# A change to a kernel

A Trainium2 kernel in raw Bass. Each change is traced through the code before it is run; then its result is given, and at the end why.

## The inputs

The reference program's inputs, by name, type and shape:

~~~text
x: float32 [64, 64, 128]
ctx_1024: float32 [64, 64, 128]
mask_1x1xSx1024_fk0: float32 [1, 1, 64, 128]
g_xattn: float32 [2]
g_ffn: float32 [2]
L0_xattn_positional_encoding: float32 [128, 128]
L0_xattn_content_bias: float32 [16, 8]
L0_xattn_position_bias: float32 [16, 8]
L0_xattn_Wq: float32 [128, 16, 8]
L0_xattn_Wkc: float32 [128, 16, 8]
L0_xattn_Wkp: float32 [128, 16, 8]
L0_xattn_Wv: float32 [128, 16, 8]
L0_xattn_Wo: float32 [16, 8, 128]
L0_ffn_W1: float32 [512, 128]
L0_ffn_b1: float32 [512]
L0_ffn_W2: float32 [128, 512]
L0_ffn_b2: float32 [128]
L0_ffn_scale: float32 []
L1_xattn_Wq: float32 [128, 128]
L1_xattn_Wk: float32 [128, 128]
L1_xattn_Wv: float32 [128, 128]
L1_xattn_Wo: float32 [128, 128]
L1_xattn_pre_g: float32 [128]
L1_xattn_pre_b: float32 [128]
L1_xattn_ln_g: float32 [128]
L1_xattn_ln_b: float32 [128]
L1_ffn_Wr: float32 [128, 8]
L1_ffn_br: float32 [8]
L1_ffn_W1: float32 [8, 128, 512]
L1_ffn_b1: float32 [8, 512]
L1_ffn_W2: float32 [8, 512, 128]
L1_ffn_b2: float32 [8, 128]
~~~

## The kernel

This version passes the check below. Parts that the changes do not touch are left out, as marked.

~~~python
from contextlib import ExitStack
import numpy as np
import concourse.bass as bass
from concourse import mybir
F32 = mybir.dt.float32
BF16 = mybir.dt.bfloat16
F32R = mybir.dt.float32r
U32 = mybir.dt.uint32
ALU = mybir.AluOpType
ACT = mybir.ActivationFunctionType
AX = mybir.AxisListType.X
P = 128
NSEQ, SEQ, D = 64, 64, 128
TILES = NSEQ * SEQ // P
GROUPS, GT = 8, 4
GN = NSEQ // GROUPS
GTOK = GT * P
NEG_INF = -1.0e9
EPS = 1e-5
H0, S0 = 16, 8
KEYS = 2 * SEQ
BLK = 16
NBLK = NSEQ // BLK
SCALE0 = 1.0 / float(np.sqrt(S0))
PARTS = 3
Q_PARTS = (0, 1, 2, 0, 1, 0)
K_PARTS = (0, 0, 0, 1, 1, 2)
WIN = SEQ - 1 + KEYS + 1
REV = KEYS + 1
H1, S1 = 8, 16
SCALE1 = 1.0 / float(np.sqrt(D))
CLIP = 10000.0
HID = 512
HC = HID // P
NE = 8
def layout(widths):
    at, out = 0, {}
    for name, w in widths:
        out[name] = (at, at + w)
        at += w
    return out, at
CONSTS, CONST_W = layout([
# ... lines 43 to 45 left out
PARAMS, PARAM_W = layout([
# ... lines 47 to 53 left out
    def put(name, a):
        c[:a.shape[0], CONSTS[name][0]:CONSTS[name][0] + a.shape[1]] = a
# ... lines 56 to 76 left out
    def __init__(self, eng, sem):
        self.eng, self.sem, self.base, self.it, self.per, self.k = eng, sem, 0, 0, 0, 0
    def enter(self, it, per):
        self.base, self.it, self.per, self.k = self.base + self.k, it, per, 0
    def leave(self, rounds):
        assert self.k == self.per, (self.k, self.per)
        self.base, self.it, self.per, self.k = self.base + rounds * self.per, 0, 0, 0
    def step(self, ins):
        self.k += 1
        ins.then_inc(self.sem, 1)
        self.eng.wait_ge(self.sem, self.base + self.it * self.per + self.k)
def flamingo_kernel(nc, x, ctx_in, mask, consts, params, weights0, weights1, w1e, w2e, b2e,
                    q_scratch, k_scratch, kp_scratch, ot_scratch, st_scratch, out):
    with ExitStack() as ctx:
        def sb(name, shape, dt=F32, stack=ctx):
            return stack.enter_context(nc.sbuf_tensor(name, shape, dt))
        def sem(name):
            return ctx.enter_context(nc.semaphore(name))
        psum = ctx.enter_context(nc.psum_tensor("psum", [P, 8, 512], F32))
        X = sb("X", [P, GROUPS, GTOK])
        C = sb("C", [P, GROUPS, GTOK])
        CST = sb("CST", [P, CONST_W])
        PRM = sb("PRM", [P, PARAM_W])
# ... lines 100 to 110 left out
        def cst(name, rows=P):
            return CST[0:rows, CONSTS[name][0]:CONSTS[name][1]]
        def prm(name, k=None):
            a, b = PARAMS[name]
            return PRM[:, a:b] if k is None else PRM[:, a + k:a + k + 1]
        def wt1(name):
            return WT1[:, WEIGHTS1[name][0]:WEIGHTS1[name][1]]
        ident = cst("ident")
        passed = sem("passed")
        def carry(eng):
            eng.sem_inc(passed, 1)
        def ln_stats(dve, count, src, ready):
            for t in range(GT):
                ins = dve.bn_stats(stats[:, t, :], src[:, t, :])
                if t == GT - 1:
                    count.step(ins)
            carry(dve)
            for t in range(GT):
                ins = dve.bn_aggr(moments[:, t, :], stats[:, t, :])
            ins.then_inc(ready, 1)
        def ln_rstd(pool, count, done):
            count.step(pool.tensor_tensor(rstd[:, :], moments[:, :, 1], eps_tile[:, :], ALU.add))
            pool.tensor_tensor(rstd[:, :], rstd[:, :], neg_half[:, :], ALU.pow).then_inc(done, 1)
        def ln_apply(dve, dst, src):
            for t in range(GT):
                ins = dve.tensor_scalar(dst[:, t, :], src[:, t, :], moments[:, t, 0:1], rstd[:, t:t + 1],
                                        ALU.subtract, ALU.mult)
            return ins
        def tiles(ap):
            return ap.rearrange("p (t c) -> p t c", t=GT)
# ... lines 141 to 143 left out
        att_ctx = ExitStack()
        UTOK = BLK * SEQ
        q_stack = [sb(f"q_stack{b}", [P, UTOK], BF16, att_ctx) for b in range(3)]
        q_content = [sb(f"q_content{b}", [P, UTOK], BF16, att_ctx) for b in range(3)]
        k_stack = [sb(f"k_stack{b}", [P, BLK * KEYS], BF16, att_ctx) for b in range(3)]
        same_block = sb("same_block", [32 * PARTS, 32], BF16, att_ctx)
        ones_rows = sb("ones_rows", [32 * PARTS, P], BF16, att_ctx)
        mask_sb = sb("mask_sb", [P, KEYS], stack=att_ctx)
        neg_mask = sb("neg_mask", [P, KEYS], stack=att_ctx)
        mask_first = sb("mask_first", [P, KEYS], BF16, att_ctx)
        mask_rest = sb("mask_rest", [P, KEYS], stack=att_ctx)
        mask_second = sb("mask_second", [P, KEYS], BF16, att_ctx)
        mask_parts = sb("mask_parts", [P, KEYS], BF16, att_ctx)
        tokens2 = sb("tokens2", [P, UTOK], BF16, att_ctx)
        proj_ctx = ExitStack()
        WT0 = sb("WT0", [P, WEIGHT0_W], stack=proj_ctx)
        c_now = sb("c_now", [P, GT, D], stack=proj_ctx)
        refT = sb("refT", [P, GN, KEYS], stack=proj_ctx)
        qz = sb("qz", [P, GTOK], stack=proj_ctx)
        qr = sb("qr", [P, GTOK], stack=proj_ctx)
        kr = sb("kr", [P, 2 * GTOK], stack=proj_ctx)
        q_part = [sb(f"q_part{b}", [P, PARTS, GTOK], BF16, proj_ctx) for b in range(2)]
        k_part = [sb(f"k_part{b}", [P, PARTS, 2 * GTOK], BF16, proj_ctx) for b in range(2)]
        peT = sb("peT", [P, KEYS], stack=proj_ctx)
        kpT = sb("kpT", [P, KEYS], stack=proj_ctx)
        kp_r = sb("kp_r", [P, KEYS], stack=proj_ctx)
        kp_part = sb("kp_part", [P, PARTS, KEYS], BF16, proj_ctx)
        bias_rows = sb("bias_rows", [P, H0], stack=proj_ctx)
        bias_diff = sb("bias_diff", [P, 1], stack=proj_ctx)
        bp = sb("bp", [H0, KEYS], stack=proj_ctx)
        bp_part = sb("bp_part", [H0, PARTS, KEYS], BF16, proj_ctx)
        def wt0(name):
            return WT0[:, WEIGHTS0[name][0]:WEIGHTS0[name][1]]
        loaded = sem("loaded")
        x_loaded = [sem(f"x_loaded{n}") for n in range(3)]
        mask_loaded = sem("mask_loaded")
        mask_ready = sem("mask_ready")
        stack_set = sem("stack_set")
# ... lines 182 to 215 left out
        q_stored = [sem(f"q_stored{b}") for b in range(2)]
        k_stored = [sem(f"k_stored{b}") for b in range(2)]
        gates_ready = sem("gates_ready")
        def passed_since(eng, sem, value):
            if not isinstance(value, int) or value > 0:
                eng.wait_ge(sem, value)
        def wait_x(eng, g):
            if isinstance(g, int) and g <= 2:
                eng.wait_ge(x_loaded[g], 32 if g < 2 else 32 * (GROUPS - 2))
        def over_groups(eng, body, count=None):
            for g in range(2):
                body(g, g % 2, g // 2)
            with eng.Fori(1, GROUPS // 2 - 1) as i:
                if count:
                    count.enter(i - 1, 2)
                for b in range(2):
                    body(2 * i + b, b, i)
                if count:
                    count.leave(GROUPS // 2 - 2)
            for g in range(GROUPS - 2, GROUPS):
                body(g, g % 2, g // 2)
        def has_next(g):
            return not isinstance(g, int) or g + 1 < GROUPS
        T_x, T_c, Q_ps = psum[:, 0, :], psum[:, 1, :], psum[:, 2, :]
        K_ps, V_ps = psum[:, 3:5, :], psum[:, 5:7, :]
        with nc.Block() as block:
            @block.sync
            def _(sp):
                sp.dma_start(PRM[:, :], params).then_inc(loaded, 16)
                sp.dma_start(CST[:, :], consts).then_inc(loaded, 16)
                sp.dma_start(WT0[:, :], weights0).then_inc(loaded, 16)
                for m in range(2):
                    sp.dma_start(mask_sb[64 * m:64 * m + 64, :], mask).then_inc(mask_loaded, 16)
                xv = x.rearrange("(g t m) s d -> (m s) g t d", t=GT, m=2)
                cv = ctx_in.rearrange("(g t m) s d -> (m s) g t d", t=GT, m=2)
                for g in range(GROUPS):
                    sp.dma_start(tiles(X[:, g, :]), xv[:, g]).then_inc(x_loaded[min(g, 2)], 16)
                    sp.dma_start(tiles(C[:, g, :]), cv[:, g]).then_inc(x_loaded[min(g, 2)], 16)
                sp.dma_start(WT1[:, :], weights1).then_inc(loaded1, 16)
                sp.wait_ge(kp_split, 1)
                sp.dma_start(kp_scratch.rearrange("a p r -> p a r"), kp_part[:, :, :]).then_inc(kp_stored, 16)
                sp.wait_ge(kp_stored, 16)
                sp.wait_ge(stack_zero, 1)
                kv = kp_scratch.rearrange("a (h s) r -> a s h r", s=S0)
                for half, at in ((0, 0), (64, REV)):
                    w = min(KEYS, WIN - at)
                    for row, part in enumerate(K_PARTS):
                        sp.dma_start(kp_stack[half + row:half + 48:len(K_PARTS), :, at:at + w],
                                     kv[part, :, :, 0:w]).then_inc(kp_stacked, 16)
                    for part in range(PARTS):
                        sp.dma_start(kp_stack[half + 48 + part:half + 49 + part, :, at:at + w],
                                     bp_part[:, part, 0:w]).then_inc(kp_stacked, 16)
                def store(scratch, part, parts, g, done):
                    at = 0
                    while at < len(parts):
                        n = at + 1
                        step = parts[n] - parts[at] if n < len(parts) and parts[n] - parts[at] in (0, 1) else None
                        while n < len(parts) and parts[n] - parts[n - 1] == step:
                            n += 1
                        src = part[:, parts[at]:parts[at] + n - at, :] if step else \
                            part[:, parts[at]:parts[at] + 1, :].broadcast_to([P, n - at, part.shape[2]])
                        sp.dma_start(scratch[:, :, at:n, g, :].rearrange("h s c t -> (h s) c t"), src)\
                          .then_inc(done, 16)
                        at = n
                def body(g, b, before):
                    sp.wait_ge(q_third, g + 1)
                    store(q_scratch, q_part[b], Q_PARTS, g, q_stored[b])
                    sp.wait_ge(k_third, g + 1)
                    store(k_scratch, k_part[b], K_PARTS, g, k_stored[b])
                over_groups(sp, body)
                for b in range(2):
                    sp.wait_ge(q_stored[b], 48 * (GROUPS // 2))
                    sp.wait_ge(k_stored[b], 48 * (GROUPS // 2))
                sp.wait_ge(kp_stacked, 16 * 18)
                sp.wait_ge(loaded1, 16)
            @block.gpsimd
            def _(pool):
                count = Count(pool, pool_p)
                pool.memset(neg_half[:, :], -0.5).then_inc(half_set, 1)
                pool.memset(eps_tile[:, :], EPS).then_inc(half_set, 1)
                for b in range(3):
                    pool.memset(q_content[b][0:64, :], 0.0).then_inc(stack_set, 1)
                pool.wait_ge(half_set, 2)
                pool.memset(kp_stack[:, :, :], 0.0).then_inc(stack_zero, 1)
                for b in range(3):
                    pool.memset(k_stack[b][0:64, :], 0.0).then_inc(stack_set, 1)
                def front(g):
                    pool.wait_ge(stats_p, g + 1)
                    ln_rstd(pool, count, rstd_p)
                    passed_since(pool, turned_p, 2 * g)
                    wait_x(pool, g)
                    carry(pool)
                    pool.tensor_copy(c_now[:, :, :], tiles(C[:, g, :])).then_inc(c_staged, 1)
                def body(g, b, before):
                    if has_next(g):
                        front(g + 1)
                    pool.wait_ge(q_second, g + 1)
                    pool.tensor_tensor(q_part[b][:, 2, :], qr[:, :], q_part[b][:, 1, :], ALU.subtract)\
                        .then_inc(q_third, 1)
                    pool.wait_ge(k_second, g + 1)
                    pool.tensor_tensor(k_part[b][:, 2, :], kr[:, :], k_part[b][:, 1, :], ALU.subtract)\
                        .then_inc(k_third, 1)
                front(0)
                over_groups(pool, body, count)
            @block.scalar
            def _(act):
                act.wait_ge(loaded, 48)
                act.activation(tanh_x[:, :], prm("g_xattn"), ACT.Tanh).then_inc(gates_ready, 1)
                act.activation(tanh_f[:, :], prm("g_ffn"), ACT.Tanh).then_inc(gates_ready, 1)
                for b in range(3):
                    act.activation(q_content[b][64:P, :].rearrange("p (n i) -> p n i", n=BLK),
                                   cst("same_token")[64:P, :].rearrange("p (o i) -> p o i", o=1)
                                   .broadcast_to([64, BLK, SEQ]), ACT.Copy).then_inc(stack_set, 1)
                act.activation(tokens2[:, :].rearrange("p (i n) -> p i n", n=BLK),
                               cst("same_token").rearrange("p (i o) -> p i o", o=1).broadcast_to([P, SEQ, BLK]),
                               ACT.Copy).then_inc(stack_set, 1)
                def front(g):
                    act.wait_ge(turned_p, 2 * g + 2)
                    passed_since(act, v_done, g)
                    act.activation(refT[:, :, 0:SEQ], T_c.rearrange("p (n i) -> p n i", n=GN), ACT.Copy)\
                        .then_inc(refc_ready, 1)
                def body(g, b, before):
                    act.wait_ge(qz_ready, g + 1)
                    passed_since(act, q_stored[b], 48 * before)
                    act.activation(q_part[b][:, 0, :], qz[:, :], ACT.Copy).then_inc(q_first, 1)
                    act.wait_ge(k_done, g + 1)
                    passed_since(act, k_stored[b], 48 * before)
                    act.activation(k_part[b][:, 0, :], K_ps.rearrange("p a b -> p (a b)"), ACT.Copy)\
                        .then_inc(k_first, 1)
                    act.wait_ge(qr_ready, g + 1)
                    act.activation(q_part[b][:, 1, :], qr[:, :], ACT.Copy).then_inc(q_second, 1)
                    if has_next(g):
                        front(g + 1)
                    act.wait_ge(kr_ready, g + 1)
                    act.activation(k_part[b][:, 1, :], kr[:, :], ACT.Copy).then_inc(k_second, 1)
                front(0)
                over_groups(act, body)
            @block.vector
            def _(dve):
# ... lines 355 to 364 left out
                def split(src, rest, part):
                    count.step(dve.tensor_copy(part[:, 0, :], src))
                    count.step(dve.tensor_tensor(rest, src, part[:, 0, :], ALU.subtract))
                    count.step(dve.tensor_copy(part[:, 1, :], rest))
                    return dve.tensor_tensor(part[:, 2, :], rest, part[:, 1, :], ALU.subtract)
                count.step(split(kpT[:, :], kp_r[:, :], kp_part))
                dve.wait_ge(bp_done, 1)
                count.step(dve.tensor_copy(bp[:, :], Q_ps[0:H0, 0:KEYS]))
                split(bp[:, :], kp_r[0:H0, :], bp_part).then_inc(kp_split, 1)
                for b in range(3):
                    dve.tensor_copy(q_stack[b][:, :], cst("bias_on").broadcast_to([P, UTOK])).then_inc(stack_set, 1)
                dve.memset(ones_rows[:, :], 1.0)
                count.step(dve.tensor_copy(same_block[:, :], cst("same_block", 32 * PARTS)))
# ... lines 378 to 388 left out
                def norm_stats(g):
                    wait_x(dve, g)
                    ln_stats(dve, count, tiles(X[:, g, :]), stats_p)
                def norm(g):
                    dve.wait_ge(stats_p, g + 1)
                    dve.wait_ge(rstd_p, g + 1)
                    passed_since(dve, turned_p, 2 * g)
                    ln_apply(dve, xn, tiles(X[:, g, :])).then_inc(xn_p, 1)
                def front(g):
                    dve.wait_ge(turned_p, 2 * g + 1)
                    passed_since(dve, v_done, g)
                    dve.tensor_copy(refT[:, :, SEQ:KEYS], T_x.rearrange("p (n i) -> p n i", n=GN))\
                       .then_inc(refx_ready, 1)
                def body(g, b, before):
                    if has_next(g):
                        carry(dve)
                        norm_stats(g + 1)
                    dve.wait_ge(q_done, g + 1)
                    passed_since(dve, q_first, g)
                    dve.tensor_scalar(qz[:, :], Q_ps, prm("cb"), SCALE0, ALU.add, ALU.mult)\
                       .then_inc(qz_ready, 1)
                    if has_next(g):
                        norm(g + 1)
                    dve.wait_ge(q_first, g + 1)
                    passed_since(dve, q_third, g)
                    dve.tensor_tensor(qr[:, :], qz[:, :], q_part[b][:, 0, :], ALU.subtract).then_inc(qr_ready, 1)
                    dve.wait_ge(k_first, g + 1)
                    passed_since(dve, k_third, g)
                    dve.tensor_tensor(kr[:, :], K_ps.rearrange("p a b -> p (a b)"), k_part[b][:, 0, :],
                                      ALU.subtract).then_inc(kr_ready, 1)
                    if has_next(g):
                        front(g + 1)
                    dve.wait_ge(v_done, g + 1)
                    dve.tensor_copy(
                        V_all[:, :, :, :].rearrange("p (g n) h s -> p g (n h s)", n=GN)[:, g, :],
                        V_ps.rearrange("p a c -> p (a c)")).then_inc(v_kept, 1)
# ... lines 425 to 429 left out
            def _(pe):
                pe.wait_ge(loaded, 48)
                pe.transpose(T_x[:, 0:P], wt0("pe"), ident).then_inc(pe_turned, 1)
                pe.wait_ge(peT_ready, 1)
                pe.matmul(T_c[:, 0:P], wt0("wkp"), peT[:, :], start=True, stop=True).then_inc(kp_done, 1)
                pe.wait_ge(kpT_ready, 1)
                pe.wait_ge(bias_ready, 1)
                pe.matmul(Q_ps[0:H0, 0:KEYS], bias_rows[:, :], kpT[:, :], start=True, stop=True)\
                  .then_inc(bp_done, 1)
                pe.wait_ge(kp_split, 1)
                def front(g):
                    pe.wait_ge(xn_p, g + 1)
                    passed_since(pe, refx_ready, g)
                    for t in range(GT):
                        mm = pe.transpose(T_x[:, t * P:(t + 1) * P], xn[:, t, :], ident)
                    mm.then_inc(turned_p, 1)
                    passed_since(pe, refc_ready, g)
                    pe.wait_ge(c_staged, g + 1)
                    for t in range(GT):
                        mm = pe.transpose(T_c[:, t * P:(t + 1) * P], c_now[:, t, :], ident)
                    mm.then_inc(turned_p, 1)
                def body(g, b, before):
                    pe.wait_ge(refx_ready, g + 1)
                    passed_since(pe, qz_ready, g)
                    pe.matmul(Q_ps, wt0("wq"), refT[:, :, SEQ:KEYS], start=True, stop=True).then_inc(q_done, 1)
                    pe.wait_ge(refc_ready, g + 1)
                    passed_since(pe, kr_ready, g)
                    for a in range(2):
                        mm = pe.matmul(K_ps[:, a, :], wt0("wkc"), refT[:, a * 4:a * 4 + 4, :],
                                       start=True, stop=True)
                    mm.then_inc(k_done, 1)
                    passed_since(pe, v_kept, g)
                    for n in range(GN):
                        mm = pe.matmul(V_ps[:, n // 4, (n % 4) * P:(n % 4 + 1) * P], refT[:, n, :],
                                       wt0("wv"), start=True, stop=True)
                    mm.then_inc(v_done, 1)
                    if has_next(g):
                        front(g + 1)
                front(0)
                over_groups(pe, body)
        proj_ctx.close()
        UNITS = H0 * NBLK
        ROUND = 3 * NBLK
        ROUNDS = UNITS // ROUND
        window = [sb(f"window{b}", [P, WIN], BF16, att_ctx) for b in range(3)]
        probs = [sb(f"probs{b}", [P, UTOK], stack=att_ctx) for b in range(2)]
        max_rows = [sb(f"max_rows{b}", [32 * PARTS, UTOK], BF16, att_ctx) for b in range(2)]
        max_quads = [sb(f"max_quads{b}", [P, 32], stack=att_ctx) for b in range(2)]
        neg_max = sb("neg_max", [32, 32], stack=att_ctx)
        max_rest = sb("max_rest", [32, 32], stack=att_ctx)
        max_mid = sb("max_mid", [32, 32], BF16, att_ctx)
        max_part = sb("max_part", [32 * PARTS, 32], BF16, att_ctx)
        v_now = [sb(f"v_now{b}", [P, BLK, 2 * S0], stack=att_ctx) for b in range(2)]
        o_sum = [sb(f"o_sum{b}", [P, UTOK], stack=att_ctx) for b in range(2)]
        unit_loaded = [sem(f"unit_loaded{b}") for b in range(3)]
        window_ready = sem("window_ready")
        scored = sem("scored")
        quads_ready = sem("quads_ready")
        quads_turned = sem("quads_turned")
        max_ready = sem("max_ready")
        rows_ready = sem("rows_ready")
        shifted = sem("shifted")
        exp_done = sem("exp_done")
        values_done = sem("values_done")
        dve_a = sem("dve_a")
        v_staged = sem("v_staged")
        o_copied = sem("o_copied")
        o_moved = [sem(f"o_moved{b}") for b in range(2)]
        S_ps = [psum[:, 2 * b:2 * b + 2, :] for b in range(3)]
        R_ps = psum[0:32, 6, 0:P]
        o_rows = [slice(32 * (b + 1), 32 * (b + 1) + 2 * S0) for b in range(2)]
        O_ps = [psum[o_rows[b], 6:8, :] for b in range(2)]
        qv = q_scratch.rearrange("h s c g t -> h (s c) (g t)")
        kv = k_scratch.rearrange("h s c g t -> h (s c) (g t)")
        def is_unit(it, k):
            return not isinstance(it, int) or 0 <= ROUND * it + k < UNITS
        def head_of(it, k):
            return (ROUND // NBLK) * it + k // NBLK
        def wait_units(eng, sem, it, k, per=1, of=1):
            done = per * ((ROUND // of) * it + (k - 1) // of + 1)
            if not isinstance(done, int) or done > 0:
                eng.wait_ge(sem, done)
        def run_steps(eng, step, rounds=ROUNDS, count=None, per=0):
            for k in range(-3, 1):
                step(0, k)
            with eng.Fori(0, rounds) as it:
                if count:
                    count.enter(it, per)
                for k in range(1, ROUND + 1):
                    step(it, k)
                if count:
                    count.leave(rounds)
            for k in range(1, UNITS - ROUND * rounds):
                step(rounds, k)
        with nc.Block() as block:
            @block.sync
            def _(sp):
                def load_unit(it, k):
                    h, blk, b = head_of(it, k), k % NBLK, k % 3
                    for half, shift in ((0, 0), (64, 1)):
                        sp.dma_start(q_stack[b][half:half + 48, 0:UTOK - shift],
                                     qv[h, :, blk * UTOK + shift:(blk + 1) * UTOK]).then_inc(unit_loaded[b], 16)
                    sp.dma_start(q_content[b][0:48, :], qv[h, :, blk * UTOK:(blk + 1) * UTOK])\
                      .then_inc(unit_loaded[b], 16)
                    sp.dma_start(k_stack[b][0:48, :], kv[h, :, blk * 2 * UTOK:(blk + 1) * 2 * UTOK])\
                      .then_inc(unit_loaded[b], 16)
                for n in range(3):
                    load_unit(0, n)
                def step(it, k):
                    if is_unit(it, k):
                        b, h, blk = k % 2, head_of(it, k), k % NBLK
                        wait_units(sp, o_copied, it, k + 1)
                        carry(sp)
                        at, rows = blk * UTOK, o_rows[b]
                        sp.dma_start(ot_scratch[h, :, at:at + UTOK], o_sum[b][rows.start:rows.start + S0, :])\
                          .then_inc(o_moved[b], 16)
                        sp.dma_start(st_scratch[h, :, at:at + UTOK], o_sum[b][rows.start + S0:rows.stop, :])\
                          .then_inc(o_moved[b], 16)
                    if is_unit(it, k + 6):
                        wait_units(sp, scored, it, k + 4)
                        carry(sp)
                        load_unit(it, k + 6)
                run_steps(sp, step, ROUNDS - 1)
                for b in range(2):
                    sp.wait_ge(o_moved[b], 32 * UNITS // 2)
            @block.gpsimd
            def _(pool):
                for b in range(2):
                    pool.memset(v_now[b][:, :, S0:2 * S0], 1.0)
                vv = V_all[:, :, :, :].rearrange("p (b n) h s -> p b n h s", b=NBLK)
                def step(it, k):
                    if is_unit(it, k + 3) and (k + 3) % NBLK == 0:
                        wait_units(pool, scored, it, k + 2)
                        carry(pool)
                        pool.tensor_copy(window[(k + 3) // NBLK % 3][:, :], kp_stack[:, head_of(it, k + 3), :])\
                            .then_inc(window_ready, 1)
                    if is_unit(it, k + 1):
                        wait_units(pool, values_done, it, k)
                        carry(pool)
                        pool.tensor_copy(v_now[(k + 1) % 2][:, :, 0:S0], vv[:, (k + 1) % NBLK, :, head_of(it, k + 1), :])\
                            .then_inc(v_staged, 1)
                run_steps(pool, step)
            @block.scalar
            def _(act):
                def step(it, k):
                    if is_unit(it, k):
                        b = k % 2
                        wait_units(act, values_done, it, k + 1)
                        wait_units(act, o_moved[b], it, k - 1, 32, 2)
                        act.activation(o_sum[b][o_rows[b], :].rearrange("p (a c) -> p a c", a=2), O_ps[b], ACT.Copy)\
                           .then_inc(o_copied, 1)
                    if is_unit(it, k + 1):
                        wait_units(act, shifted, it, k + 2)
                        wait_units(act, values_done, it, k)
                        act.activation(probs[(k + 1) % 2][:, :].rearrange("p (n i) -> p i n", n=BLK),
                                       S_ps[(k + 1) % 3].rearrange("p a (i n) -> p (a i) n", n=BLK), ACT.Exp)\
                           .then_inc(exp_done, 1)
                run_steps(act, step)
            @block.vector
            def _(dve):
                count = Count(dve, dve_a)
                def step(it, k):
                    if is_unit(it, k + 2):
                        wait_units(dve, quads_turned, it, k + 3)
                        count.step(dve.tensor_reduce(neg_max[:, :], R_ps.rearrange("p (q c) -> p c q", q=4), AX,
                                                     ALU.max, negate=True))
                        count.step(dve.tensor_copy(max_part[0:32, :], neg_max[:, :]))
                        count.step(dve.tensor_tensor(max_rest[:, :], neg_max[:, :], max_part[0:32, :], ALU.subtract))
                        dve.tensor_copy(max_part[32:64, :], max_rest[:, :])
                        count.step(dve.tensor_copy(max_mid[:, :], max_rest[:, :]))
                        dve.tensor_tensor(max_part[64:96, :], max_rest[:, :], max_mid[:, :], ALU.subtract)\
                           .then_inc(max_ready, 1)
                        wait_units(dve, max_ready, it, k + 3)
                        wait_units(dve, shifted, it, k + 1)
                        dve.tensor_tensor(
                            max_rows[k % 2][:, :].rearrange("p (b c) -> p b c", c=32),
                            max_part[:, :].rearrange("p (o c) -> p o c", o=1).broadcast_to([32 * PARTS, 32, 32]),
                            same_block[:, :].rearrange("p (b o) -> p b o", o=1).broadcast_to([32 * PARTS, 32, 32]),
                            ALU.mult).then_inc(rows_ready, 1)
                    if is_unit(it, k + 3):
                        wait_units(dve, scored, it, k + 4)
                        dve.tensor_reduce(max_quads[(k + 3) % 2][:, :],
                                          S_ps[(k + 3) % 3].rearrange("p a (b c) -> p (a b) c", c=32), AX, ALU.max,
                                          apply_transpose=True).then_inc(quads_ready, 1)
                run_steps(dve, step, count=count, per=4 * ROUND)
            @block.tensor
            def _(pe):
                def content(it, k, part):
                    b = k % 3
                    sv = S_ps[b].rearrange("p a (i n) -> p a i n", n=BLK)
                    qn = q_content[b][:, :].rearrange("p (n a i) -> p n a i", n=BLK, a=2)
                    if part == 0:
                        wait_units(pe, exp_done, it, k - 2)
                        for a in range(2):
                            pe.matmul(S_ps[b][:, a, :], mask_parts[:, :], tokens2[:, 512 * a:512 * a + 512],
                                      start=True, stop=False, skip_group_check=True)
                        wait_units(pe, unit_loaded[b], it, k + 1, 64, 3)
                    for n in range(part * BLK // 2, (part + 1) * BLK // 2):
                        for a in range(2):
                            pe.matmul(sv[:, a, :, n], k_stack[b][:, n * KEYS:(n + 1) * KEYS], qn[:, n, a, :],
                                      start=False, stop=False, skip_group_check=True)
                def positions(it, k):
                    b, wnd = k % 3, window[k // NBLK % 3]
                    sv = S_ps[b].rearrange("p a (i n) -> p a i n", n=BLK)
                    qi = q_stack[b][:, :].rearrange("p (n i) -> p i n", n=BLK)
                    if k % NBLK == 0:
                        pe.wait_ge(window_ready, head_of(it, k) + 1)
                    for i in range(SEQ):
                        mm = pe.matmul(sv[:, i // 32, i % 32, :], wnd[:, SEQ - 1 - i:SEQ - 1 - i + KEYS], qi[:, i, :],
                                       start=False, stop=False, skip_group_check=True)
                    mm.then_inc(scored, 1)
                def step(it, k):
                    if is_unit(it, k):
                        b = k % 2
                        wait_units(pe, v_staged, it, k + 1)
                        wait_units(pe, exp_done, it, k + 1)
                        wait_units(pe, o_copied, it, k - 1)
                        for n in range(BLK):
                            mm = pe.matmul(O_ps[b][:, n // 8, n % 8 * SEQ:(n % 8 + 1) * SEQ], v_now[b][:, n, :],
                                           probs[b][:, n * SEQ:(n + 1) * SEQ], start=True, stop=True,
                                           tile_position=(0, 32 * (b + 1)))
                        mm.then_inc(values_done, 1)
                    if is_unit(it, k + 3):
                        content(it, k + 3, 0)
                    if is_unit(it, k + 2):
                        wait_units(pe, quads_ready, it, k + 3)
                        wait_units(pe, max_ready, it, k + 2)
                        pe.transpose(R_ps, max_quads[k % 2][:, :], ident).then_inc(quads_turned, 1)
                    if is_unit(it, k + 3):
                        content(it, k + 3, 1)
                    if is_unit(it, k + 1):
                        wait_units(pe, rows_ready, it, k + 2)
                        for a in range(2):
                            mm = pe.matmul(S_ps[(k + 1) % 3][:, a, :], ones_rows[:, :],
                                           max_rows[(k + 1) % 2][:, 512 * a:512 * a + 512],
                                           start=False, stop=True, skip_group_check=True)
                        mm.then_inc(shifted, 1)
                    if is_unit(it, k + 3):
                        positions(it, k + 3)
                run_steps(pe, step)
# ... lines 670 to 675 left out
        R = {name: sem(name) for name in (
# ... lines 677 to 693 left out
        W_OUT = D + 8 * HC
        w2x = sb("w2x", [P, GT, HC, W_OUT])
        low = sb("low", [P, GT * HC, 8])
        c2 = sb("c2", [P, GT, D])
        cn = sb("cn", [P, GT, D])
# ... lines 699 to 710 left out
        on = sb("on", [P, GT, D])
# ... lines 712 to 727 left out
        bank = [psum[:, n, :] for n in range(8)]
        ffn_ps = psum[:, 0:2, 0:2 * W_OUT].rearrange("p b (u c) -> p b u c", u=2)
        AHEAD = {"relu_done": 2, "expert_done": 2, "added": 1}
        LOWER_AT = {0: 0, 1: 1, 2: 3, 3: 6, 4: 8, 5: 10, 6: 12, 7: 14, 8: 16, 9: 18, 10: 21, 11: 23}
        UPPER_AT = {0: 0, 1: 2, 2: 3, 3: 4, 4: 7, 5: 8, 6: 9, 7: 10, 8: 12, 9: 15, 10: 17, 11: 19, 12: 20,
                    13: 22, 14: 24}
        before = {}
        def half_before(g, b):
            return (g - b) // 2 if isinstance(g, int) else before[b]
        def since(eng, name, value):
            if not isinstance(value, int) or value > 0:
                eng.wait_ge(R[name], value + AHEAD.get(name, 0))
        def over_rounds(eng, lower, upper, experts, counts=()):
            def a_round(g_lower, g_upper, g_experts, b):
                low_at = {at: s for s, at in LOWER_AT.items()}
                up_at = {at: s for s, at in UPPER_AT.items()}
                for slot in range(3 * (NE + 1)):
                    if g_experts is not None:
                        experts(g_experts, b, slot // 3, slot % 3)
                    if g_lower is not None and slot in low_at:
                        lower(low_at[slot], g_lower, b)
                    if g_upper is not None and slot in up_at:
                        upper(up_at[slot], g_upper, 1 - b)
# ... lines 751 to 762 left out
        with nc.Block() as block:
            @block.sync
            def _(sp):
                sp.sem_inc(stored[1], 16)
                both = ((sums, st_scratch.rearrange("h s t -> (h s) t")),
                        (O_all, ot_scratch.rearrange("h s t -> (h s) t")))
                for dst, src in both:
                    sp.dma_start(dst[:, 0, :], src[:, 0:GTOK]).then_inc(R["first_loaded"], 16)
                for dst, src in both:
                    sp.dma_start(dst[:, 1:GROUPS, :].rearrange("p g t -> p (g t)"), src[:, GTOK:])\
                      .then_inc(R["o_loaded"], 16)
                sp.dma_start(W1E[:, :, :], w1e).then_inc(experts_loaded, 16)
                sp.dma_start(W2E[:, :, :, :], w2e).then_inc(experts_loaded, 16)
                sp.dma_start(B2E[:, :], b2e).then_inc(experts_loaded, 16)
                with sp.Fori(0, GROUPS // 2) as i:
                    for b in range(2):
                        sp.wait_ge(R["res_ready"], 2 * i + b + 1)
                        sp.dma_start(ov[:, 2 * i + b, :, :], acc[b][:, :, :]).then_inc(stored[b], 16)
                for b in range(2):
                    sp.wait_ge(stored[b], 16 * (GROUPS // 2 + b))
            @block.gpsimd
            def _(pool):
                count = Count(pool, R["pool_r"])
                def stage(g):
                    since(pool, "c_turned", g)
                    since(pool, "cn_ready", g)
                    carry(pool)
                    pool.tensor_copy(c2[:, :, :], tiles(C[:, g, :])).then_inc(R["c_staged1"], 1)
                def norms(first, n):
                    for k in range(n):
                        pool.wait_ge(R["stats_r"], first + k + 1)
                        ln_rstd(pool, count, R["rstd_r"])
                stage(0)
                pool.memset(w2x[:, :, :, D:], 0.0).then_inc(R["w2x_set"], 1)
                norms(0, 1)
                stage(1)
                norms(1, 3)
                with pool.Fori(1, GROUPS - 1) as g:
                    count.enter(g - 1, 6)
                    norms(6 * g - 2, 3)
                    stage(g + 1)
                    norms(6 * g + 1, 3)
                    count.leave(GROUPS - 2)
                norms(6 * GROUPS - 8, 6)
                norms(6 * GROUPS - 2, 2)
# ... lines 808 to 813 left out
                def copy(dst, src, need, ready, n, **kw):
                    act.wait_ge(R[need], n)
                    act.activation(dst, src, kw.pop("func", ACT.Copy), **kw).then_inc(R[ready], 1)
# ... lines 817 to 863 left out
                def experts(g, b, e, third):
                    if e < NE and third == 0:
                        for c in range(HC):
                            act.wait_ge(R["hidden_done"], NE * HC * g + HC * e + c + 1)
                            if c == 0:
                                since(act, "expert_done", NE * g + e - 1)
                            act.activation(hE[e % 2][:, c, :], bank[5 + c % 2], ACT.Relu,
                                           bias=prm("b1_1", HC * e + c)).then_inc(R["relu_done"], 1)
                over_rounds(act, lower, upper, experts)
            @block.vector
            def _(dve):
# ... lines 875 to 877 left out
                dve.sem_inc(R["added"], AHEAD["added"])
                def norm(dst, src):
                    ln_stats(dve, count, src, R["stats_r"])
                    norms.k += 1
                    done = norms.base + norms.it * norms.per + norms.k
                    dve.wait_ge(R["stats_r"], done)
                    dve.wait_ge(R["rstd_r"], done)
                    return ln_apply(dve, dst, src)
                def row(name):
                    return prm(name).rearrange("p (o d) -> p o d", o=1).broadcast_to([P, GT, D])
                def turn_sums(group):
                    count.step(dve.reciprocal(sums[:, group, :], sums[:, group, :]))
                def lower(s, g, b):
                    xg = tiles(X[:, g, :])
                    if isinstance(g, int) and s in (5, 8):
                        dve.wait_ge(R["o_loaded"], 32)
                        for group in {(0, 5): (1, 2), (0, 8): (3,), (1, 5): (4, 5), (1, 8): (6, 7)}[g, s]:
                            turn_sums(group)
                    if s == 0:
                        since(dve, "cn_turned", g)
                        dve.wait_ge(R["c_staged1"], g + 1)
                        norm(cn, c2).then_inc(R["cn_ready"], 1)
                        if isinstance(g, int) and g == 0:
                            dve.wait_ge(R["first_loaded"], 32)
                            turn_sums(0)
                        since(dve, "y_done", g)
                        dve.tensor_tensor(oT[:, :], O_all[:, g, :], sums[:, g, :], ALU.mult)\
                           .then_inc(R["oT_ready"], 1)
                    if s == 1:
                        dve.wait_ge(R["y_done"], g + 1)
                        dve.scalar_tensor_tensor(out=x1[:, :, :], in0=tiles(bank[1]), scalar=tanh_x[:, 0:1], in1=xg,
                                                 op0=ALU.mult, op1=ALU.add).then_inc(R["x1_ready"], 1)
                        dve.wait_ge(R["x1_ready"], g + 1)
                        norm(xn, x1).then_inc(R["xn_ready"], 1)
                    if s == 3:
                        dve.wait_ge(R["even1_picked"], g + 1)
                        dve.tensor_tensor(
                            even1[:, :, :],
# ... lines 916 to 963 left out
                    if s == 11:
                        since(dve, "xm_turned", g)
                        norm(xm, xn).then_inc(R["xm_ready"], 1)
                def upper(s, g, b):
                    xg = tiles(X[:, g, :])
# ... lines 969 to 1003 left out
                    if s == 10:
# ... lines 1005 to 1009 left out
                        carry(dve)
                        norm(x3, xg).then_inc(R["x3_ready"], 1)
                    if s == 12:
                        dve.wait_ge(R["logits_done"], g + 1)
# ... lines 1014 to 1071 left out
            def _(pe):
                def turn(dst, src, done):
                    for t in range(GT):
                        mm = pe.transpose(dst[:, t * P:(t + 1) * P], src[:, t, :], ident)
                    mm.then_inc(R[done], 1)
                pe.sem_inc(R["expert_done"], AHEAD["expert_done"])
                def second_ffn(g, tiles_now):
                    for t in tiles_now:
                        for r in range(HC):
                            mm = pe.matmul(ffn_ps[:, t // 2, t % 2, :], hT[:, r, t * P:(t + 1) * P], w2x[:, t, r, :],
                                           start=(t % 2 == 0 and r == 0), stop=(r == HC - 1),
                                           skip_group_check=True)
                    return mm
                def lower(s, g, b):
                    if s == 1:
                        pe.wait_ge(R["c_staged1"], g + 1)
                        since(pe, "xm_ready", g)
                        turn(bank[0], c2, "c_turned")
                        pe.wait_ge(R["cn_ready"], g + 1)
                        turn(bank[2], cn, "cn_turned")
                        pe.wait_ge(R["oT_ready"], g + 1)
                        for t in range(GT):
                            mm = pe.matmul(bank[1][:, t * P:(t + 1) * P], oT[:, t * P:(t + 1) * P], wt1("wo0"),
                                           start=True, stop=True)
                        mm.then_inc(R["y_done"], 1)
                    if s == 2:
                        pe.wait_ge(R["cT_ready"], g + 1)
                        pe.wait_ge(R["knT_ready"], g + 1)
                        pe.matmul(bank[0], wt1("wk1"), knT[:, :], start=True, stop=True).then_inc(R["k_done1"], 1)
                        for t in range(GT):
                            mm = pe.matmul(bank[2][:, t * P:(t + 1) * P], cT[:, t * P:(t + 1) * P], wt1("wv1"),
                                           start=True, stop=True)
                        mm.then_inc(R["v_done1"], 1)
                    if s == 3:
                        pe.wait_ge(R["xn_ready"], g + 1)
                        pe.wait_ge(R["k_ready1"], g + 1)
                        turn(bank[0], xn, "x_turned")
                        for t in range(GT):
                            mm = pe.matmul(bank[1][0:32, 0:P], cst("sel_first")[:, 32 * t:32 * t + 32], xn[:, t, :],
# ... lines 1111 to 1239 left out
def kernel(**inputs):
# ... lines 1241 to 1243 left out
    def packed(pieces, width):
        a = np.concatenate([p.reshape(P, -1) for p in pieces], 1)
        assert a.shape == (P, width), a.shape
        return np.ascontiguousarray(a)
    def row(v):
        return np.tile(v.reshape(1, -1), (P, 1))
# ... lines 1250 to 1267 left out
    ins = [nc.dram_tensor(k, a.shape, mybir.dt.from_np(a.dtype), kind="ExternalInput").ap()
           for k, a in arrays.items()]
    scratch = [nc.dram_tensor("q_scratch", [H0, S0, len(Q_PARTS), GROUPS, GTOK], BF16, kind="Internal").ap(),
               nc.dram_tensor("k_scratch", [H0, S0, len(K_PARTS), GROUPS, 2 * GTOK], BF16, kind="Internal").ap(),
               nc.dram_tensor("kp_scratch", [PARTS, P, KEYS], BF16, kind="Internal").ap(),
               nc.dram_tensor("ot_scratch", [H0, S0, NSEQ * SEQ], F32, kind="Internal").ap(),
               nc.dram_tensor("st_scratch", [H0, S0, NSEQ * SEQ], F32, kind="Internal").ap()]
    out = nc.dram_tensor("out", [NSEQ, SEQ, D], F32, kind="ExternalOutput").ap()
# ... lines 1276 to 1279 left out
~~~

## The check

Each version is built for the chip and then run in the instruction-level simulator with its race detector on. The run must end, and the outputs must be finite and agree with the reference within bounds. A version can fail by a data race, a semaphore race, a deadlock, NaN or inf, wrong values, a read of memory that it has not written, or a refusal by the build. The simulator fills memory that was never written with NaN and refuses most reads of bytes that still belong to an earlier tile.

## Change 1, to the kernel above

~~~diff
--- before.py
+++ after.py
@@ -236,6 +236,23 @@
                 body(g, g % 2, g // 2)
         def has_next(g):
             return not isinstance(g, int) or g + 1 < GROUPS
+        UNITS = H0 * NBLK
+        ROUND = 3 * NBLK
+        ROUNDS = UNITS // ROUND
+        unit_loaded = [sem(f"unit_loaded{b}") for b in range(3)]
+        qv = q_scratch.rearrange("h s c g t -> h (s c) (g t)")
+        kv = k_scratch.rearrange("h s c g t -> h (s c) (g t)")
+        def head_of(it, k):
+            return (ROUND // NBLK) * it + k // NBLK
+        def load_unit(sp, it, k):
+            h, blk, b = head_of(it, k), k % NBLK, k % 3
+            for half, shift in ((0, 0), (64, 1)):
+                sp.dma_start(q_stack[b][half:half + 48, 0:UTOK - shift],
+                             qv[h, :, blk * UTOK + shift:(blk + 1) * UTOK]).then_inc(unit_loaded[b], 16)
+            sp.dma_start(q_content[b][0:48, :], qv[h, :, blk * UTOK:(blk + 1) * UTOK])\
+              .then_inc(unit_loaded[b], 16)
+            sp.dma_start(k_stack[b][0:48, :], kv[h, :, blk * 2 * UTOK:(blk + 1) * 2 * UTOK])\
+              .then_inc(unit_loaded[b], 16)
         T_x, T_c, Q_ps = psum[:, 0, :], psum[:, 1, :], psum[:, 2, :]
         K_ps, V_ps = psum[:, 3:5, :], psum[:, 5:7, :]
         with nc.Block() as block:
@@ -278,14 +295,18 @@
                           .then_inc(done, 16)
                         at = n
                 def body(g, b, before):
+                    if isinstance(g, int) and g == GROUPS - 2:
+                        for parity in range(2):
+                            sp.wait_ge(q_stored[parity], 48 * before)
+                            sp.wait_ge(k_stored[parity], 48 * before)
+                        sp.wait_ge(stack_set, 10)
+                        for n in range(3):
+                            load_unit(sp, 0, n)
                     sp.wait_ge(q_third, g + 1)
                     store(q_scratch, q_part[b], Q_PARTS, g, q_stored[b])
                     sp.wait_ge(k_third, g + 1)
                     store(k_scratch, k_part[b], K_PARTS, g, k_stored[b])
                 over_groups(sp, body)
-                for b in range(2):
-                    sp.wait_ge(q_stored[b], 48 * (GROUPS // 2))
-                    sp.wait_ge(k_stored[b], 48 * (GROUPS // 2))
                 sp.wait_ge(kp_stacked, 16 * 18)
                 sp.wait_ge(loaded1, 16)
             @block.gpsimd
@@ -468,9 +489,6 @@
                 front(0)
                 over_groups(pe, body)
         proj_ctx.close()
-        UNITS = H0 * NBLK
-        ROUND = 3 * NBLK
-        ROUNDS = UNITS // ROUND
         window = [sb(f"window{b}", [P, WIN], BF16, att_ctx) for b in range(3)]
         probs = [sb(f"probs{b}", [P, UTOK], stack=att_ctx) for b in range(2)]
         max_rows = [sb(f"max_rows{b}", [32 * PARTS, UTOK], BF16, att_ctx) for b in range(2)]
@@ -481,7 +499,6 @@
         max_part = sb("max_part", [32 * PARTS, 32], BF16, att_ctx)
         v_now = [sb(f"v_now{b}", [P, BLK, 2 * S0], stack=att_ctx) for b in range(2)]
         o_sum = [sb(f"o_sum{b}", [P, UTOK], stack=att_ctx) for b in range(2)]
-        unit_loaded = [sem(f"unit_loaded{b}") for b in range(3)]
         window_ready = sem("window_ready")
         scored = sem("scored")
         quads_ready = sem("quads_ready")
@@ -499,12 +516,8 @@
         R_ps = psum[0:32, 6, 0:P]
         o_rows = [slice(32 * (b + 1), 32 * (b + 1) + 2 * S0) for b in range(2)]
         O_ps = [psum[o_rows[b], 6:8, :] for b in range(2)]
-        qv = q_scratch.rearrange("h s c g t -> h (s c) (g t)")
-        kv = k_scratch.rearrange("h s c g t -> h (s c) (g t)")
         def is_unit(it, k):
             return not isinstance(it, int) or 0 <= ROUND * it + k < UNITS
-        def head_of(it, k):
-            return (ROUND // NBLK) * it + k // NBLK
         def wait_units(eng, sem, it, k, per=1, of=1):
             done = per * ((ROUND // of) * it + (k - 1) // of + 1)
             if not isinstance(done, int) or done > 0:
@@ -524,17 +537,9 @@
         with nc.Block() as block:
             @block.sync
             def _(sp):
-                def load_unit(it, k):
-                    h, blk, b = head_of(it, k), k % NBLK, k % 3
-                    for half, shift in ((0, 0), (64, 1)):
-                        sp.dma_start(q_stack[b][half:half + 48, 0:UTOK - shift],
-                                     qv[h, :, blk * UTOK + shift:(blk + 1) * UTOK]).then_inc(unit_loaded[b], 16)
-                    sp.dma_start(q_content[b][0:48, :], qv[h, :, blk * UTOK:(blk + 1) * UTOK])\
-                      .then_inc(unit_loaded[b], 16)
-                    sp.dma_start(k_stack[b][0:48, :], kv[h, :, blk * 2 * UTOK:(blk + 1) * 2 * UTOK])\
-                      .then_inc(unit_loaded[b], 16)
-                for n in range(3):
-                    load_unit(0, n)
+                for b in range(2):
+                    sp.wait_ge(q_stored[b], 48 * (GROUPS // 2))
+                    sp.wait_ge(k_stored[b], 48 * (GROUPS // 2))
                 def step(it, k):
                     if is_unit(it, k):
                         b, h, blk = k % 2, head_of(it, k), k % NBLK
@@ -548,7 +553,7 @@
                     if is_unit(it, k + 6):
                         wait_units(sp, scored, it, k + 4)
                         carry(sp)
-                        load_unit(it, k + 6)
+                        load_unit(sp, it, k + 6)
                 run_steps(sp, step, ROUNDS - 1)
                 for b in range(2):
                     sp.wait_ge(o_moved[b], 32 * UNITS // 2)
@@ -894,15 +899,15 @@
                         for group in {(0, 5): (1, 2), (0, 8): (3,), (1, 5): (4, 5), (1, 8): (6, 7)}[g, s]:
                             turn_sums(group)
                     if s == 0:
-                        since(dve, "cn_turned", g)
-                        dve.wait_ge(R["c_staged1"], g + 1)
-                        norm(cn, c2).then_inc(R["cn_ready"], 1)
                         if isinstance(g, int) and g == 0:
                             dve.wait_ge(R["first_loaded"], 32)
                             turn_sums(0)
                         since(dve, "y_done", g)
                         dve.tensor_tensor(oT[:, :], O_all[:, g, :], sums[:, g, :], ALU.mult)\
                            .then_inc(R["oT_ready"], 1)
+                        since(dve, "cn_turned", g)
+                        dve.wait_ge(R["c_staged1"], g + 1)
+                        norm(cn, c2).then_inc(R["cn_ready"], 1)
                     if s == 1:
                         dve.wait_ge(R["y_done"], g + 1)
                         dve.scalar_tensor_tensor(out=x1[:, :, :], in0=tiles(bank[1]), scalar=tanh_x[:, 0:1], in1=xg,
@@ -1087,13 +1092,13 @@
                         pe.wait_ge(R["c_staged1"], g + 1)
                         since(pe, "xm_ready", g)
                         turn(bank[0], c2, "c_turned")
-                        pe.wait_ge(R["cn_ready"], g + 1)
-                        turn(bank[2], cn, "cn_turned")
                         pe.wait_ge(R["oT_ready"], g + 1)
                         for t in range(GT):
                             mm = pe.matmul(bank[1][:, t * P:(t + 1) * P], oT[:, t * P:(t + 1) * P], wt1("wo0"),
                                            start=True, stop=True)
                         mm.then_inc(R["y_done"], 1)
+                        pe.wait_ge(R["cn_ready"], g + 1)
+                        turn(bank[2], cn, "cn_turned")
                     if s == 2:
                         pe.wait_ge(R["cT_ready"], g + 1)
                         pe.wait_ge(R["knT_ready"], g + 1)
~~~

### Trace

1. The diff, in order.
 - UNITS, ROUND, ROUNDS, `unit_loaded`, `qv`, `kv`, `head_of` and `load_unit` move above the first block; `load_unit` takes `sp`.
 - First block, sync, g = 6: new waits on `q_stored`, `k_stored` and `stack_set`, then loads of units 0..2 into `q_stack`, `q_content`, `k_stack`.
 - First block, sync, end: the waits `q_stored[b]` and `k_stored[b]` >= 192 are removed.
 - Second block, sync: the three initial loads go; those 192 waits come in at its head. `load_unit(sp, it, k + 6)` follows.
 - DVE `lower` s = 0: oT is made before the norm of c2.
 - PE `lower` s = 1: the wo0 matmuls into bank 1 come before the turn of cn into bank 2.

2. Names. The sync function has its own `kv = kp_scratch.rearrange(...)`. Does `load_unit` pick that up? It is defined in `flamingo_kernel`, so its `kv` is the k_scratch view there. `UTOK` and the stack buffers are defined before it. The names hold.

3. Which DRAM columns do the early loads read? Units 0, 1, 2 give h = 0 and blk 0, 1, 2. q columns are 0:1024, 1024:2048, 2048:3072; the shifted copy starts one later and stops at the same end. One group is 512 columns, so these are groups 0..5. For k, 2048 columns a block over 1024 a group is again groups 0..5. Still to be stored are groups 6 and 7, q columns 3072:4096, which are disjoint.

4. Are groups 0..5 stored? `Q_PARTS` splits into runs (0,1,2), (0,1), (0); `K_PARTS` into (0,0,0), (1,1), (2): three DMAs each, 48 a group. At g = 6, `before` = 3 and the wait is 144 on each parity. Parity 0 has issued groups 0, 2, 4 and parity 1 groups 1, 3, 5: exactly 144 each, nothing later issued. Full counts mean the data landed, as the Trainium skill's DMA page states.

5. `sp.wait_ge(stack_set, 10)`. The printed increments are: pool 3 (q_content) + 3 (k_stack), ScalarE 3 + 1 (tokens2), DVE 3 (q_stack), in all 13. Can 10 be met with the q_stack copies missing? Taken alone, yes: pool's 6 and ScalarE's 4 make 10. But sync has passed `q_third` >= 6. Pool's q_third for g = 5 follows all its memsets in its queue and waited for `q_second`, which ScalarE gave after its own four setup writes and after `qr_ready`, which DVE gave after the q_stack copies. The skill calls those queues strict FIFO, and the kernel itself waits only on the last of several `bn_stats`. So all 13 lie before the wait through that chain. The count 10 proves little by itself, and a strict semaphore check could object to it; the data stays ordered.

6. The targets of the early loads: rows 0:48 and 64:112 of q_stack, rows 0:48 of q_content and k_stack. No printed line of the first block reads them after the setup. ScalarE's q_content rows 64:128 do not meet rows 0:48. They live in `att_ctx`, so `proj_ctx.close()` does not free them.

7. `unit_loaded[b]` gets 4 × 16 = 64 from each early load; PE waits 64 for units 0..2 and 128 for unit 3. Same totals as before.

8. The removed waits. At the end of the first block, sync formerly held back until every store of q_part and k_part had landed; then came `proj_ctx.close()`. Now sync leaves with the stores of groups 6 and 7 possibly in flight, reading `q_part[0]`, `q_part[1]`, `k_part[0]`, `k_part[1]`. Only sync waits for them in the second block. Does another engine write the freed bytes before any link to that wait?

9. Addresses, counted per partition from the start of the `proj_ctx` region, with the closed stack reused in order. WT0 is used as five pieces, pe, wkp, wq, wkc, wv, each 128 columns: 2560 bytes (its layout line is left out). Then c_now 2048, refT 4096, qz 2048, qr 2048, kr 4096 reach 16896. So `q_part[0]` is 16896..19968, `q_part[1]` up to 23040, k_part from there to 35328.
 New tensors: window 3 × 384 = 1152; probs to 9344; max_rows to 13440; max_quads to 13696; neg_max, max_rest, max_mid, max_part to 14080; v_now to 16128; `o_sum[0]` 16128..20224; `o_sum[1]` to 24320.
 Pool's immediate v_now memset and window copy miss q_part. `o_sum[0]` covers all of `q_part[0]`. A WT0 up to about 1470 columns would still leave an overlap.

10. Is the first write of `o_sum[0]` ordered after sync's 192 waits? ScalarE at step k = 0 waits `values_done` >= 1; the `o_moved` wait has value 32 × ((-2)//2 + 1) = 0 and is skipped. PE at k = 0 issues the values matmuls of unit 0 first, needing `v_staged` >= 1 and `exp_done` >= 1, then `content(it, 3, 0)`. Only that content waits for `unit_loaded[0]` >= 128, the first load sync issues after its 192 waits. Units 0..2 were loaded in the first block, so nothing of unit 0 reaches back to those waits. In the first block ScalarE waited `q_stored` only to 144.
 So ScalarE's write to `o_sum[0]` rows 32:48 and the store DMA of group 6 reading `q_part[0]`, all 128 partitions, have no ordering between them. Before the change the sync waits stood ahead of the block end and closed this.

11. Does the block boundary itself help? Nothing printed waits for a DMA there besides explicit semaphore waits, and the skill gives the completion semaphore as the ordering for DMA data. In time the store would likely be done long before unit 0's output, but the detector looks for an ordering. For unit 1, PE's values come after unit 3's content, so `o_sum[1]` is ordered.

12. Does unit 3 read groups 6 and 7 safely? Step k = -3 loads it after the 192 waits. Yes.

13. The last hunks. DVE at s = 0 now waits y_done = g, multiplies, then norms. PE at s = 1 waits `oT_ready`, runs the matmuls, then waits `cn_ready`. DVE at s = 1 waits `y_done` g+1, given by PE without needing anything later; no cycle. turn_sums(0) still waits `first_loaded` 32, and its count step simply comes earlier in the same engine's sequence. The bank 1 matmul still follows a DVE signal for the group. Parts of `lower` are left out; the printed lines show no fault.

14. Weighing. The reorder and the early reads hold. The count 10 of 13 is a lesser doubt, as every increment lies before the wait. The removed end-of-block waits leave the group 6 store reading memory that ScalarE reuses as `o_sum[0]`, with no semaphore between them. The forecast is a data race, with the unseen WT0 width and the allocator's order as the uncertainty.

Verdict before the run: it fails with a data race (chance of passing: 27 in 100).

### Result

The version failed with a data race.

~~~text
RaceCondition: Single-core race (core 0)
WRITE(o_sum0) without proper synchronization with prior op READ(q_part0) that updates q_stored0 to 192, but this WRITE only waited on q_stored0 >= 144. The prior op is SDMA packets on HWDGE queue of SP (qSPDynamicHW) engines 0,1,2,3,4,5,6,7,8,9,10,11,12,13,14,15 (#91 on engine 0).
Prior Instruction I-209 :  SP DMACopy out=[dt.bfloat16@q_scratch_set+23552:[[24576, 128], [1, 512]]] in=[dt.bfloat16@q_part0_set:[[1536, 128], [1, 512]]] queue=qSPDynamicHW mode=Copy oob_is_err=True cce_op=AluOpType.bypass single_packet=False ant_dge_precooked=True  update:S[q_stored0]+=16
Current Instruction I-1697 : ACT Activation wait:S[values_done]>=1 out=[dt.float32@o_sum0_set+32768:[[1024, 16], [1, 1024]]] in=[dt.float32@psum_set+134144:[[4096, 16], [1, 1024]], 0, 1, 0] func=ActivationFunctionType.Copy  update:S[o_copied]++1
~~~

## Trying a fix

Step 10 found it: ACT I-1697 writes `o_sum0` having waited only `q_stored0` >= 144, while SP I-209 reads `q_part0` and completes it at 192. ScalarE needs the full counts directly; its first `o_sum` write is the latest place, and early loads stay.

~~~diff
--- before.py
+++ after.py
@@ -582,4 +582,8 @@
                         wait_units(act, values_done, it, k + 1)
                         wait_units(act, o_moved[b], it, k - 1, 32, 2)
+                        if k == 0:
+                            for parity in range(2):
+                                act.wait_ge(q_stored[parity], 48 * (GROUPS // 2))
+                                act.wait_ge(k_stored[parity], 48 * (GROUPS // 2))
                         act.activation(o_sum[b][o_rows[b], :].rearrange("p (a c) -> p a c", a=2), O_ps[b], ACT.Copy)\
                            .then_inc(o_copied, 1)
~~~

`k == 0` occurs only in the prologue, so ScalarE waits once, before either `o_sum` is written, for all four totals of 192. Those stores were issued in the first block and need nothing from the second, so no cycle arises. Remaining risks are the `stack_set` count of 10 against 13 printed increments, and the reordered third block, where left-out bank readers could show a hidden race. Both look smaller than the cured fault. Chance of passing: 82 in 100.

The patched version passed the check.

The run confirms that these waits cure the reported race, with the early loads kept; the patched version was not run on a chip. "ScalarE needs the full counts directly" is too strict: a chain of waits would also do. By step 9's addresses the `k_stored` waits are more than `o_sum0` needs. Unit 0's output copy may no longer overlap the stores. The wait for 10 on `stack_set` could name all 13 printed increments. The reordered third block was not tested alone.

## Why change 1 failed

The rule, from the Trainium skill's DMA page: of the values of a DMA's semaphore only the full count shows that it is done, so a wait for that count, direct or through a chain, is what orders a compute engine's rewrite behind a DMA that reads the buffer; here `o_sum0`'s first write had no such wait and nothing else ordered it. In the passing kernel sync's waits for 192 at the first block's end protected the reuse after `proj_ctx.close()`. On a chip the order is equally missing, and a late store would send wrong q data to `q_scratch`; the much later write makes this improbable.

The trace in hindsight. Steps 8 to 10 decided it; steps 8 and 10 hold. Step 9 rests on the left-out width of `WT0` and a guess at allocator order; the message confirms the overlap of `o_sum0` with `q_part0`, not those addresses. Step 11's timing remark is a guess; the result settles that the block boundary supplies no such order.

Step 5's doubt about the count 10 is answered for the check: the patched version keeps that count and passed. The order of the setup writes still comes from the chain of waits that step 5 traces, not from the number 10.

To carry over. When a wait on store completion moves past the close of an allocation scope, list which later tensors reuse the stored buffers' bytes, and check that each first writer, on every engine, has a chain of waits back to the full store count.
